# A change to a kernel

A Trainium2 kernel in raw Bass. Each change is traced through the code before it is run; then its result is given, and at the end why.

## The inputs

The reference program's inputs, by name, type and shape:

~~~text
x: float32 [2, 1024, 2048]
ctx_4096: float32 [2, 2048, 2048]
L0_xattn_x1_scale: float32 [1]
L0_xattn_x1_zp: float32 [1]
L0_xattn_x2_scale: float32 [1]
L0_xattn_x2_zp: float32 [1]
L0_ffn_weight_q3: int8 [131072, 12]
L0_ffn_weight_norm: float32 [131072, 1]
L0_ffn_bias: float32 [2048]
~~~

## The kernel

This version passes the check below. Parts that the changes do not touch are left out, as marked.

~~~python
import concourse.bass as bass
from concourse import mybir
from contextlib import ExitStack
P = 128
B, M, D = 2, 1024, 2048
N = 512
NC = D // N
T = D // P
RT = M // P
NT = B * RT
I = 4
G = NT // I
H1 = B * NC * RT // I
# ... lines 14 to 19 left out
NEWTON = 3
XL = 7 + 3 * NEWTON
COPIES = 32
YL = 7 + 3 * NEWTON
UNITS = T // 2
WPREP = 3
DVE_SUMS = WPREP + 1
def build(nc, x, ctx, s1, z1, s2, z2, wq, wn, bias, out):
# ... lines 28 to 32 left out
    x_rows = x.rearrange("b m n -> (b m) n")
    out_rows = out.rearrange("b m n -> (b m) n")
    x1_rows = nc.dram_tensor("x1_scratch", [NT * P, D], fp32, kind="Internal").ap()
    stack = ExitStack()
    with stack:
        def sb(name, shape, dt):
            return stack.enter_context(nc.sbuf_tensor(name, shape, dt))
        def sem(name):
            return stack.enter_context(nc.semaphore(name))
        W = sb("W", [P, NC, 2, T, N], fp16)
        u2 = W[:, 1]
        def u1T_rows(b, r, half):
            rows_ = W[:, NC - 1 - b].rearrange("p a t n -> p (a t n)")
            if half is None:
                return rows_[:, bass.ds(r * D, D)]
            return rows_[:, bass.ds(r * D + half * (D // 2), D // 2)]
        yT = sb("yT", [P, I, 2, T, P], fp16)
        ctx_in = yT[:, :].rearrange("p i a t m -> p (i a t m)").bitcast(fp32).rearrange(
            "p (a n) -> p a n", a=4)
        x_in = W[:, 0].rearrange("p a t n -> p (a t n)").bitcast(fp32).rearrange("p (a n) -> p a n", a=4)
        y0_in = W[:, NC - 1].rearrange("p a t n -> p (a t n)").bitcast(fp32).rearrange("p (a n) -> p a n", a=I)
        full = sb("full", [P, D], fp32)
# ... lines 55 to 57 left out
        rows = sb("rows", [P, 2, D], fp16)
        resid = sb("resid", [P, I, N], fp32)
        misc = sb("misc", [P, D], fp32)
        shift = misc[0:2 * COPIES, 0:N // 2].bitcast(fp16)
        colpart = misc[:, N:2 * N].bitcast(fp16).rearrange("p (j n) -> p j n", j=2)
        coltmp = misc[:, 2 * N:4 * N].bitcast(fp16).rearrange("p (j n) -> p j n", j=4)
        scratch = sb("scratch", [P, 5 * N], fp32)
        words = scratch[:, 0:2 * N].bitcast(i32).rearrange("p (a n) -> p a n", a=2)
        bytes_in = scratch[:, 0:2 * N].bitcast(u8)[:, 0:NC * BYTES].rearrange(
            "p (o k) -> p o k", o=NC)
        norms_all = scratch[:, 0:2 * N]
        wtmp = scratch[:, 2 * N:5 * N]
        y_in = [full[:, :], scratch[:, 0:D]]
        wf = wtmp[:, 0:2 * N].rearrange("p (a n) -> p a n", a=2)
# ... lines 72 to 74 left out
        scaled = wtmp[:, 2 * N:3 * N]
        bytes_h = wtmp.bitcast(fp16)[:, 0:NC * BYTES].rearrange("p (o k) -> p o k", o=NC)
        norms_in = norms_all[:, 3 * D // 8:D // 2].rearrange("p (o k) -> p o k", o=NC)
        norms_2 = sb("norms_2", [P, NC, P], fp32)
        ident_h = sb("ident_h", [P, P], fp16)
        ident_f = sb("ident_f", [P, P], fp32)
        ones_h = sb("ones_h", [P, P], fp16)
        par = sb("par", [P, 4], fp32)
        drv = sb("drv", [P, 16], fp32)
        inv1, inv2, c1, c2, d1, d2, s12, d1c, s12d2, kd1, amax, gmax, wexp, wscale = (
# ... lines 85 to 92 stand in the diff
        rowsum = sb("rowsum", [P, NT], fp32)
        rowadd = sb("rowadd", [P, NT], fp32)
        acc = [stack.enter_context(nc.psum_tensor(f"acc{i}", [P, N], fp32)) for i in range(I)]
        tpA = stack.enter_context(nc.psum_tensor("tpA", [P, 2 * N], fp16))
        tpB = stack.enter_context(nc.psum_tensor("tpB", [P, 2 * N], fp16))
        tp = [tpA, tpB]
        psC = stack.enter_context(nc.psum_tensor("psC", [P, N], fp32))
        tpW = stack.enter_context(nc.psum_tensor("tpW", [P, 2 * N], fp16))
        tpy = [tpA[:, :], tpB[:, :], psC[:, :].bitcast(fp16), tpW[:, :]]
        sums = tpW[:, 0:2 * NT].bitcast(fp32)
# ... lines 103 to 106 left out
        x_loaded = [sem(f"x_loaded{j}") for j in range(4)]
        resid_loaded = [sem(f"resid_loaded{i}") for i in range(I)]
        stored = [sem(f"stored{i}") for i in range(I)]
        y0_loaded = [sem(f"y0_loaded{i}") for i in range(I)]
        x1_loaded = [sem(f"x1_loaded{j}") for j in range(2)]
# ... lines 112 to 127 left out
        xstat_link = sem("xstat_link")
        x_rounded = sem("x_rounded")
        u1_ready = sem("u1_ready")
        u1T_done = sem("u1T_done")
        u1T_ready = sem("u1T_ready")
        rowsum_done = sem("rowsum_done")
        rowsum_ready = sem("rowsum_ready")
# ... lines 135 to 141 stand in the diff
        y_ready = sem("y_ready")
        yl_ready = sem("yl_ready")
        yT_done = sem("yT_done")
        yT_ready = sem("yT_ready")
        norms2_ready = sem("norms2_ready")
# ... lines 147 to 157 left out
        def tiles_before(h, i):
            return I * h + i + 1
        @block.sync
        def _(sp):
            def load_resid(h, i):
                if h < H1:
                    s, j = h // 2, h % 2
                    n, c = RT * (s // NC) + I * j + i, s % NC
                    src = x_rows[n * P:(n + 1) * P, c * N:(c + 1) * N]
                else:
                    g, c = (h - H1) // NC, (h - H1) % NC
# ... lines 169 to 176 stand in the diff
                    load_resid(h, 3)
                elif h + 1 < H1 + G * NC:
                    load_resid(h + 1, i - 1)
            def store_x1(h, i):
                s, j = h // 2, h % 2
                n, c = RT * (s // NC) + I * j + i, s % NC
                sp.wait_ge(tile_done, tiles_before(h, i))
                sp.dma_start(x1_rows[n * P:(n + 1) * P, c * N:(c + 1) * N], resid[:, i]).then_inc(stored[i], 16)
            def load_y0(i):
                if i == 0:
                    sp.wait_ge(acc_ready, RT * NC)
                    for n in range(I):
                        sp.wait_ge(stored[n], 16 * RT)
                sp.dma_start(y0_in[:, i], x1_rows[i * P:(i + 1) * P, :]).then_inc(y0_loaded[i], 16)
            def load_x1(g, i):
                y = g * I + i
                if isinstance(g, int) and g == 1 and i < 2:
                    sp.wait_ge(wl_ready, NC * UNITS)
                else:
                    sp.wait_ge(yl_ready, y - 1)
                sp.dma_start(y_in[i % 2], x1_rows[bass.ds(y * P, P), :]).then_inc(x1_loaded[i % 2], 16)
            def load_weights(c):
                if isinstance(c, int) and c == 0:
                    sp.wait_ge(amax_ready, 1)
                else:
                    sp.wait_ge(code_link, 16 * c)
                sp.dma_start(bytes_in, wq_chunks[:, bass.ds(c * NC, NC), :]).then_inc(bytes_loaded, 16)
                sp.dma_start(norms_in[:, :, :], wn_chunks[:, bass.ds(c * NC, NC), :]).then_inc(norms_loaded, 16)
            wq_chunks = wq.rearrange("g b -> (g b)").rearrange("(o p k) -> p o k", p=P, k=BYTES // 4).bitcast(u8)
            wn_chunks = wn.rearrange("g b -> (g b)").rearrange("(o p k) -> p o k", p=P, k=D // GROUP)
            for n, v in enumerate((s1, z1, s2, z2)):
                sp.dma_start(par[:, n:n + 1], v.partition_broadcast(P)).then_inc(par_loaded, 16)
            for pair in range(2):
                for slot in (2 * pair, 2 * pair + 1):
                    sp.dma_start(x_in[:, slot], x_rows[slot * P:(slot + 1) * P, :]).then_inc(x_loaded[slot], 16)
                for v in (2 * pair, 2 * pair + 1):
                    slot = (v + 2) % 4
                    sp.dma_start(ctx_in[:, slot].rearrange("p (t n) -> p t n", t=4),
                                 ctx[0, v * 4 * P:(v + 1) * 4 * P, 0:N].rearrange("(t p) n -> p t n", p=P)
                                 ).then_inc(ctx_loaded[slot], 16)
            def next_x(m):
                sp.wait_ge(x_rounded, m - 3)
                sp.dma_start(x_in[:, m % 4], x_rows[m * P:(m + 1) * P, :]).then_inc(x_loaded[m % 4], 16)
# ... lines 220 to 225 left out
            for v in (4, 5):
                sp.wait_ge(ctx_rounded, v - 3)
                sp.dma_start(ctx_in[:, v - 2].rearrange("p (t n) -> p t n", t=4),
                             ctx[0, (v - 4) * 4 * P:(v - 3) * 4 * P, N:2 * N].rearrange("(t p) n -> p t n", p=P)
                             ).then_inc(ctx_loaded[v - 2], 16)
            load_resid(0, 2)
            sp.dma_start(norms_all.rearrange("p (o k) -> p o k", k=D // GROUP), wn_chunks).then_inc(normsall_loaded, 16)
            for h in range(H1):
                if h == 3:
                    load_weights(0)
# ... lines 236 to 249 stand in the diff
                        load_x1(1, 1)
                    if i == I - 1 and weights:
                        load_weights(c + 2)
                    sp.wait_ge(tile_done, h * I + (i + 1))
                    sp.dma_start(out_rows[bass.ds((g * I + i) * P, P), bass.ds(c * N, N)], resid[:, i]).then_inc(stored[i], 16)
                    if i == 0:
                        n, cc, j, hh = g * I + 3, c, 3, h
                    elif last_c:
                        n, cc, j, hh = g * I + (I + i - 1), 0, i - 1, h + 1
                    else:
                        n, cc, j, hh = g * I + (i - 1), c + 1, i - 1, h + 1
# ... lines 261 to 268 stand in the diff
            step2(0, NC - 1, True, False)
            with sp.Fori(1, G - 1) as g:
                load_x1(g + 1, 0)
                load_x1(g + 1, 1)
                with sp.Fori(0, NC - 1) as c:
                    step2(g, c, False, False)
                step2(g, NC - 1, True, False)
            with sp.Fori(0, NC - 1) as c:
                step2(G - 1, c, False, True)
            step2(G - 1, NC - 1, True, True)
            for i in range(I):
                sp.wait_ge(stored[i], 16 * (H1 + G * NC))
        @block.gpsimd
        def _(pool):
# ... lines 283 to 286 left out
            for m in (ident_h, ident_f):
                pool.affine_select(out=m[:, :], in_=m[:, :], compare_op=ALU.not_equal, fill=1.0, base=0,
                                   pattern=[[-1, P]], channel_multiplier=1).then_inc(const_set, 1)
            pool.wait_ge(amax_ready, 1)
            pool.partition_all_reduce(gmax, amax, P, bass.bass_isa.ReduceOp.max).then_inc(gmax_ready, 1)
        @block.scalar
        def _(act):
            def load_ctx(v):
                b, c, q = v // 16, v // 4 % NC, v % 4
                load_ctx_at(2 + v % 2, b * D + q * 4 * P, c * N)
            def load_ctx_at(slot, row, col):
# ... lines 298 to 308 stand in the diff
                    slot = (v + 2) % 4
                    act.wait_ge(ctx_loaded[slot], 16)
                else:
                    slot = 2 + a
                    act.wait_ge(ctx_loaded[slot], vp * 16)
                if not (isinstance(v, int) and v == 0):
# ... lines 315 to 322 stand in the diff
                act.activation(x_q, x_in[:, slot], ACT.Relu, bias=small[:, 6, a:a + 1],
                               scale=small[:, 5, a:a + 1]).then_inc(x_rounded, 1)
                if load is not None:
                    act.wait_ge(x_rounded, m + 1)
                    load_x(load, a)
            def transposed_x(pair, slot, b):
                m = pair * 2 + slot
                for a in range(2):
                    act.wait_ge(u1T_done, m * 2 + (a + 1))
                    act.activation(u1T_rows(b, m - RT * b, a), tp[a][:, :], ACT.Copy).then_inc(u1T_ready, 1)
# ... lines 333 to 335 left out
            def weights_prep(c):
# ... lines 337 to 340 left out
                for w, (bank, half) in enumerate(((tpB, 0), (tpW, 1))):
                    act.activation(words[:, w].bitcast(fp32), bank[:, half * N:(half + 1) * N], ACT.Copy,
                                   scale=65536.0).then_inc(top_ready, 1)
            def weights_high(n, c, t, src):
                act.wait_ge(wf_ready, n + 1)
                act.activation(W[:, c, 0, bass.ds(t, 2), :], src, ACT.Copy).then_inc(wh_ready, 1)
            def y_high(g, i):
                y = g * I + i
                if isinstance(g, int) and g == 0:
                    src = y0_in[:, i]
                    act.wait_ge(y0_loaded[i], 16)
# ... lines 352 to 358 stand in the diff
                else:
                    act.wait_ge(u1T_done, 2 * NT)
                act.activation(rows[:, 0], src, ACT.Identity, bias=small[:, 6, i:i + 1],
                               scale=small[:, 5, i:i + 1]).then_inc(yh_ready, 1)
            def transposed_y(y, i, part):
# ... lines 364 to 376 left out
            round_x(0, 0, None)
            round_ctx(0, 1)
            round_x(0, 1, None)
            transposed_x(0, 0, 0)
            transposed_x(0, 1, 0)
            round_x(1, 0, None)
            round_ctx(1, 0)
            round_x(1, 1, None)
            round_ctx(1, 1)
            shift_rows(0)
            transposed_x(1, 0, 0)
            transposed_x(1, 1, 0)
            round_x(2, 0, 4)
# ... lines 390 to 405 stand in the diff
                    h = j + 2 * s
                    def ctx_step(a):
                        round_ctx(h + 2, a)
                        if isinstance(j, int):
                            if h + 3 >= 2 * B * NC:
# ... lines 411 to 414 left out
                        act.wait_ge(ctx_rounded, h * 2 + (a + 5))
                        row = [b * D + q * 4 * P for b, q in ((now // NC, 2 + a), (nxt // NC, a))]
                        col = [n % NC * N for n in (now, nxt)]
                        load_ctx_at(2 + a, j * (row[1] - row[0]) + row[0] if now != nxt else row[(h + 3) % 2 == 0],
                                    j * (col[1] - col[0]) + col[0])
# ... lines 420 to 432 stand in the diff
                        n = j + 2 * (s - WPREP)
                        weights_high(n, 0, n * 2, wf)
                if s in (1, 2, B * NC - 2):
                    for j in range(2):
                        step(j)
# ... lines 438 to 440 left out
            shift_rows(B * NC - 1)
            act.wait_ge(shift_ready, B * NC)
            act.wait_ge(ctx_rounded, 4 * B * NC)
# ... lines 444 to 448 left out
            def next_group(g):
                y_high(g + 1, 0)
                for i in range(I):
                    act.wait_ge(acc_ready, g * (I * NC) + (I * (H1 + NC - 1) + i + 1))
# ... lines 453 to 461 left out
            act.wait_ge(acc_ready, I * H1)
# ... lines 463 to 465 left out
                chunk_high(c)
            next_group(0)
            with act.Fori(1, G - 1) as g:
                next_group(g)
# ... lines 470 to 477 stand in the diff
                    TT(t, y, y, ALU.mult).then_inc(signal, 1)
                    dve.wait_ge(signal, base + (3 * k + 2))
                    STT(t, t, -0.5, v, ALU.mult, ALU.mult).then_inc(signal, 1)
                    dve.wait_ge(signal, base + (3 * k + 3))
# ... lines 482 to 493 stand in the diff
                    last.then_inc(xstat_link, 1)
            def x_scale(pair):
                base = pair * XL
                if not (isinstance(pair, int) and pair == 0):
                    dve.wait_ge(x_rounded, pair * 2)
                dve.wait_ge(xstat_link, base + 1)
                nc.vector.memset(small[:, 4, :], EPS)
                for a in range(2):
                    last = nc.vector.bn_aggr(mv_x[:, a, :], bn_x[:, a].rearrange("p c k -> p (c k)"))
                last.then_inc(xstat_link, 1)
# ... lines 504 to 510 stand in the diff
                dve.wait_ge(xstat_link, base + (6 + 3 * NEWTON))
                TS(small[:, 6, 0:2], small[:, 3, 0:2], -1.0, par[:, 1:2], ALU.mult, ALU.add).then_inc(xstat_link, 1)
            def take_x(pair, slot):
                m = pair * 2 + slot
                dve.wait_ge(x_rounded, m + 1)
                if not (isinstance(m, int) and m < 2):
                    dve.wait_ge(u1T_done, m * 2 - 2)
                TS(rows[:, slot], x_q, 255.0, c1, ALU.min, ALU.subtract).then_inc(u1_ready, 1)
            def take_ctx(vp, slot, s, q):
                dve.wait_ge(ctx_rounded, vp * 2 + (slot + 1))
                if s >= 2:
                    dve.wait_ge(acc_ready, RT * (s - 1))
                TS(u2[:, s % 2, bass.ds(q * 4, 4), :], ctx_q.rearrange("p (t n) -> p t n", t=4),
                   255.0, c2, ALU.min, ALU.subtract).then_inc(u2_ready, 1)
            def sum_ctx(s, j):
                n = j + 2 * (s - DVE_SUMS)
                dve.wait_ge(u2_ready, s * 4 + (j * 2 + 2))
                if not (isinstance(n, int) and n == 0):
                    dve.wait_ge(colpart_ready, n)
                TT(coltmp, u2[:, s % 2, bass.ds(j * 8, 4), :], u2[:, s % 2, bass.ds(j * 8 + 4, 4), :],
                   ALU.add).then_inc(col_link, 1)
                dve.wait_ge(col_link, n * 2 + 1)
                TT(coltmp[:, 0:2], coltmp[:, 0:2], coltmp[:, 2:4], ALU.add).then_inc(col_link, 1)
# ... lines 534 to 536 left out
                TT(colpart[:, j, :], coltmp[:, 0], coltmp[:, 1], ALU.add).then_inc(colpart_ready, 1)
            def shift_low(s):
                low = slice(COPIES, 2 * COPIES)
                dve.wait_ge(shift_high, s + 1)
                STT(shift[low], psC[low, :], d1c[low], shift[low], ALU.mult, ALU.subtract).then_inc(shift_ready, 1)
# ... lines 542 to 576 stand in the diff
                src = y0_in[:, i] if isinstance(g, int) and g == 0 else y_in[i % 2]
                TS(src, src, small[:, 5, i:i + 1], small[:, 6, i:i + 1], ALU.mult, ALU.add).then_inc(y_ready, 1)
                dve.wait_ge(y_ready, y + 1)
                if not (isinstance(y, int) and y == 0):
                    dve.wait_ge(yT_done, y * 4)
                TT(rows[:, 1], src, rows[:, 0], ALU.subtract).then_inc(yl_ready, 1)
            def weights_in(c):
                dve.wait_ge(norms_loaded, c * 16 + 16)
                if not (isinstance(c, int) and c == 0):
                    dve.wait_ge(normsT_done, c)
                nc.vector.tensor_copy(
                    norms_2[:, :, :].rearrange("p o (k two) -> p (o k) two", two=2),
                    norms_in[:, :, :].rearrange("p o k -> p (o k)").unsqueeze(2).to_broadcast(
                        [P, NC * D // GROUP, 2])).then_inc(norms2_ready, 1)
                dve.wait_ge(bytes_loaded, c * 16 + 16)
                if not (isinstance(c, int) and c == 0):
                    dve.wait_ge(wl_ready, c * UNITS)
                nc.vector.tensor_copy(bytes_h, bytes_in).then_inc(bytesh_ready, 1)
            def weights_words(c):
                for w, (mid, low) in enumerate(((tpA[:, N:2 * N], tpA[:, 0:N]), (tpW[:, 0:N], tpB[:, N:2 * N]))):
                    dve.wait_ge(top_ready, c * 2 + 2)
                    wordf = words[:, w].bitcast(fp32)
                    STT(wordf, mid, 256.0, wordf, ALU.mult, ALU.add).then_inc(word_link, 1)
                    dve.wait_ge(word_link, c * 4 + (2 * w + 1))
                    STT(words[:, w], low, 1.0, wordf, ALU.mult, ALU.add).then_inc(word_link, 1)
            def weights_unit(n, c, word):
                dve.wait_ge(word_link, c * 4 + 4)
                if not (isinstance(n, int) and n == 0):
                    dve.wait_ge(wl_ready, n)
                    dve.wait_ge(code_link, n * 2)
                TS(codes[:, 0], words[:, word], 7, None, ALU.bitwise_and)
                TS(codes[:, 1], words[:, word], 3, 7, ALU.logical_shift_right, ALU.bitwise_and).then_inc(code_link, 1)
                dve.wait_ge(code_link, n * 2 + 1)
                TS(words[:, word], words[:, word], 6, None, ALU.logical_shift_right).then_inc(code_link, 1)
                dve.wait_ge(scaled_ready, c + 1)
                STT(wf, codes, -3.5, scaled.unsqueeze(1).to_broadcast([P, 2, N]), ALU.add, ALU.mult).then_inc(wf_ready, 1)
            def weights_low(n, c, t, src):
                dve.wait_ge(wh_ready, n + 1)
                TT(W[:, c, 1, bass.ds(t, 2), :], src, W[:, c, 0, bass.ds(t, 2), :], ALU.subtract).then_inc(wl_ready, 1)
            def weights_unit2(c, u):
# ... lines 617 to 620 left out
                for k in range(2):
                    last = TS(codes2[:, a, k], words[:, word], 3 * (t + k), 7, ALU.logical_shift_right, ALU.bitwise_and)
                last.then_inc(code_link, 2)
# ... lines 624 to 626 left out
                STT(wf2[:, a], codes2[:, a], -3.5, scaled.unsqueeze(1).to_broadcast([P, 2, N]),
                    ALU.add, ALU.mult).then_inc(wf_ready, 1)
# ... lines 629 to 636 left out
            link(TT(s12, par[:, 0:1], par[:, 2:3], ALU.mult))
            for c_, z_ in ((c1, par[:, 1:2]), (c2, par[:, 3:4])):
                link(TS(c_, z_, 0.0, 255.0, ALU.max, ALU.min))
                link(TS(c_, c_, ROUND, None, ALU.add))
                link(TS(c_, c_, ROUND, None, ALU.subtract))
            TT(d2, c2, par[:, 3:4], ALU.subtract)
            link(TT(d1, c1, par[:, 1:2], ALU.subtract))
            TS(kd1, d1, float(D), None, ALU.mult)
            TT(s12d2, s12, d2, ALU.mult)
            TS(d1c, d1, 1.0 / COPIES, None, ALU.mult).then_inc(drv_ready, 1)
            dve.wait_ge(drv_ready, 1)
            x_partial(0, 0)
            x_partial(0, 1)
            x_scale(0)
            take_ctx(0, 0, 0, 0)
            take_x(0, 0)
            x_partial(1, 0)
            take_ctx(0, 1, 0, 1)
            take_x(0, 1)
            x_partial(1, 1)
            x_scale(1)
            take_x(1, 0)
            take_ctx(1, 0, 0, 2)
            x_partial(2, 0)
            take_x(1, 1)
            x_partial(2, 1)
            take_ctx(1, 1, 0, 3)
            x_scale(2)
            for s in range(B * NC):
                b, c = s // NC, s % NC
                shift_low(s)
                if s == WPREP:
                    weights_words(0)
                if s == NC + 1:
                    row_sums(1)
# ... lines 672 to 678 stand in the diff
                        take_x(2, 0)
                        tile(1)
                        x_partial(3, 0)
                        take_x(2, 1)
                        x_partial(3, 1)
# ... lines 684 to 735 stand in the diff
                                weights_in(1)
# ... lines 737 to 750 stand in the diff
                    nc.vector.tensor_reduce(out=amax, in_=norms_all, axis=AX.X, op=ALU.max,
                                            apply_absolute_value=True).then_inc(amax_ready, 1)
                if s == 1:
                    dve.wait_ge(gmax_ready, 1)
                    TS(wexp, gmax, 2.0 ** -100, 2.0 ** 100, ALU.max, ALU.min).then_inc(wscale_link, 1)
                    dve.wait_ge(wscale_link, 1)
                    TS(wexp.bitcast(i32), wexp.bitcast(i32), 0x7F800000, None, ALU.bitwise_and).then_inc(wscale_link, 1)
# ... lines 758 to 760 left out
                    TS(wscale, wscale, 2.0 / 7.0, None, ALU.mult).then_inc(wscale_link, 2)
            dve.wait_ge(rowsum_ready, B)
            TS(rowadd[:, :], rowsum[:, :], kd1, s12d2, ALU.add, ALU.mult).then_inc(rowadd_link, 1)
            dve.wait_ge(rowadd_link, 1)
            dve.wait_ge(bias_loaded, 16)
            def residual(h, i, n, c):
                dve.wait_ge(resid_loaded[i], h * 16 + 16)
                STT(resid[:, i], resid[:, i], rowadd[:, bass.ds(n, 1)], misc[:, bass.ds(c * N, N)],
                    ALU.add, ALU.add).then_inc(resid_ready, 1)
            def finish_out(h, i):
                dve.wait_ge(resid_ready, (h - H1) * I + (i + 1))
                dve.wait_ge(acc_ready, h * I + (i + 1))
                STT(resid[:, i], acc[i][:, :], wexp, resid[:, i], ALU.mult, ALU.add).then_inc(tile_done, 1)
            def step2(g, c):
                h = g * NC + c + H1
                for i in range(I):
                    residual(h, i, g * I + i, c)
# ... lines 778 to 788 stand in the diff
                for u in range(UNITS):
                    weights_unit2(c, u)
                    if u > 0:
                        weights_low(c * UNITS + (UNITS + u - 1), c + 1, 2 * (u - 1), wf2[:, (u - 1) % 2])
# ... lines 793 to 796 left out
                weights_low(c * UNITS + (2 * UNITS - 1), c + 1, 2 * (UNITS - 1), wf2[:, 1])
                residual(h, I - 1, I - 1, c)
            with dve.Fori(0, NC - 2) as c:
                chunk_step(c)
# ... lines 801 to 813 stand in the diff
            with dve.Fori(0, NC) as c:
                step2(G - 1, c)
        @block.tensor
        def _(pe):
            def transpose_x(pair, slot):
                m = pair * 2 + slot
                pe.wait_ge(u1_ready, m + 1)
                for a in range(2):
                    if not (isinstance(m, int) and m == 0):
                        pe.wait_ge(u1T_ready, m * 2 + (a - 1))
                    for t in range(T // 2):
                        k = a * T // 2 + t
                        last = nc.tensor.transpose(tp[a][:, t * P:(t + 1) * P],
                                                   rows[:, slot, k * P:(k + 1) * P], ident_h[:, :])
                    last.then_inc(u1T_done, 1)
            def transpose_y(y):
                for part, ready in enumerate((yh_ready, yl_ready)):
                    pe.wait_ge(ready, y + 1)
                    for a in range(2):
                        if not (isinstance(y, int) and y == 0):
                            pe.wait_ge(yT_ready, y * 4 + (2 * part + a - 3))
                        for t in range(T // 2):
                            k = a * T // 2 + t
                            last = nc.tensor.transpose(tpy[2 * part + a][:, t * P:(t + 1) * P],
                                                       rows[:, part, k:D:T], ident_h[:, :])
                        last.then_inc(yT_done, 1)
            def transpose_weights(c):
                pe.wait_ge(norms2_ready, c + 1)
                for o in range(NC):
                    last = nc.tensor.transpose(psC[:, o * P:(o + 1) * P], norms_2[:, o, :], ident_f[:, :])
                last.then_inc(normsT_done, 1)
                pe.wait_ge(bytesh_ready, c + 1)
                for k in range(BP):
                    bank, half = ((tpA, 0), (tpA, 1), (tpB, 0), (tpB, 1), (tpW, 0), (tpW, 1))[k]
                    for o in range(NC):
                        last = nc.tensor.transpose(bank[:, half * N + o * P:half * N + (o + 1) * P],
                                                   bytes_h[:, o, k:BYTES:BP], ident_h[:, :])
                last.then_inc(bytesT_done, 1)
            def sum_slices(s, q0, q1):
                if s > 0:
                    pe.wait_ge(shift_ready, s)
                if s == WPREP:
                    pe.wait_ge(scaled_ready, 1)
                for t in range(4 * q0, 4 * q1):
                    last = nc.tensor.matmul(psC[:, :], ones_h[:, :], u2[:, s % 2, t, :], start=(t == 0), stop=(t == T - 1))
                if q1 == 4:
                    last.then_inc(colsum_done, 1)
            def sum_columns(s):
                pe.wait_ge(colpart_ready, 2 * (s - DVE_SUMS + 1))
                pe.wait_ge(shift_ready, s)
                for j in range(2):
                    last = nc.tensor.matmul(psC[:, :], ones_h[:, :], colpart[:, j, :], start=(j == 0), stop=(j == 1))
                last.then_inc(colsum_done, 1)
# ... lines 867 to 870 left out
            def finish1(i, s, r):
                pe.wait_ge(shift_ready, s + 1)
                nc.tensor.matmul(acc[i][:, :], ones_h[0:2 * COPIES, :], shift, start=False, stop=True).then_inc(acc_ready, 1)
                if s % NC == 0:
                    b = s // NC
                    for t in range(T):
                        last = nc.tensor.matmul(sums[:, bass.ds(RT * b + r, 1)], u1T_rows(b, r, None)[:, t * P:(t + 1) * P],
                                                ones_h[:, 0:1], start=(t == 0), stop=(t == T - 1))
                    last.then_inc(rowsum_done, 1)
            def product1(h, i, s, j):
                b = s // NC
                if s % NC == 0:
                    pe.wait_ge(u1T_ready, (j * I + (RT * b + i + 1)) * 2)
                if not (isinstance(h, int) and h == 0):
                    pe.wait_ge(tile_done, h * I + (i + 1 - I))
# ... lines 886 to 890 left out
            def product2(h, i, y, c, first):
                if first:
                    pe.wait_ge(yT_ready, y * 4 + 4)
                pe.wait_ge(tile_done, h * I + (i + 1 - I))
                for t in range(T):
# ... lines 896 to 899 left out
                    last = nc.tensor.matmul(acc[i][:, :], yl, wh, start=False, stop=(t == T - 1))
                last.then_inc(acc_ready, 1)
# ... lines 902 to 922 left out
            for s in range(1, B * NC):
# ... lines 924 to 930 left out
                def step(j):
                    h = j + 2 * s
                    for i in range(I):
                        if s == WPREP - 1 and j == 1 and i == I - 1:
                            pe.wait_ge(shift_ready, WPREP)
                            pe.wait_ge(u1T_ready, 2 * NT)
# ... lines 937 to 944 stand in the diff
                                pe.wait_ge(shift_ready, B * NC)
                            transpose_y(j * 2 + i // 2)
                if s in (1, 2, B * NC - 1):
                    for j in range(2):
# ... lines 949 to 952 left out
            def step2(g, c, first=False):
                for i in range(I):
                    product2(g * NC + c + H1, i, g * I + i, c, first)
            def last_step2(g):
                for i in range(I):
                    product2(g * NC + (H1 + NC - 1), i, g * I + i, NC - 1, False)
                    transpose_y(g * I + (I + i))
            def chunk_products(c):
                pe.wait_ge(wl_ready, c * UNITS + UNITS)
                for i in range(I):
                    product2(c + H1, i, i, c, True)
# ... lines 964 to 983 left out
def kernel(**inputs):
# ... lines 985 to 996 left out
    args.append(nc.dram_tensor("out_0", (B, M, D), _mybir.dt.float32, kind="ExternalOutput").ap())
# ... lines 998 to 1000 left out
~~~

## The check

Each version is built for the chip and then run in the instruction-level simulator with its race detector on. The run must end, and the outputs must be finite and agree with the reference within bounds. A version can fail by a data race, a semaphore race, a deadlock, NaN or inf, wrong values, a read of memory that it has not written, or a refusal by the build. The simulator fills memory that was never written with NaN and refuses most reads of bytes that still belong to an earlier tile.

## Change 1, to the kernel above

~~~diff
--- before.py
+++ after.py
@@ -85,8 +85,7 @@
             drv[:, n:n + 1] for n in range(14))
         warm = drv[:, 15:16]
         bn_x = sb("bn_x", [P, 2, NC, 6], fp32)
-        bn_1 = sb("bn_1", [P, NT, NC, 6], fp32)
-        bn_g = sb("bn_g", [P, I, NC * 6], fp32)
+        bn_1 = sb("bn_1", [P, I, NC, 6], fp32)
         mv_x = sb("mv_x", [P, 2, 2], fp32)
         mv_1 = sb("mv_1", [P, I, 2], fp32)
         small = sb("small", [P, 8, I], fp32)
@@ -135,7 +134,6 @@
         acc_ready = sem("acc_ready")
         resid_ready = sem("resid_ready")
         tile_done = sem("tile_done")
-        stats_done = sem("stats_done")
         rowadd_link = sem("rowadd_link")
         ystat_link = sem("ystat_link")
         yh_ready = sem("yh_ready")
@@ -169,8 +167,6 @@
                     src = x1_rows[(I * g + i) * P:(I * g + i + 1) * P, c * N:(c + 1) * N]
                 if h > 0:
                     sp.wait_ge(stored[i], 16 * h)
-                    if h <= H1:
-                        sp.wait_ge(stats_done, tiles_before(h - 1, i))
                 sp.dma_start(resid[:, i], src).then_inc(resid_loaded[i], 16)
             def load_ahead(h, i):
                 if i == 0:
@@ -236,14 +232,16 @@
                 for i in range(I):
                     store_x1(h, i)
                     load_ahead(h, i)
-                    if i == I - 1 and H1 - 2 - I <= h < H1 - 2:
-                        load_y0(h - (H1 - 2 - I))
+                    if i % 2 == 1 and h in (2 * NC, 2 * NC + 1):
+                        load_y0(2 * (h - 2 * NC) + i // 2)
                     if i == 1 and h == H1 - 2:
                         load_weights(1)
             sp.wait_ge(acc_ready, I * H1)
             sp.dma_start(misc[:, :], bias.partition_broadcast(P)).then_inc(bias_loaded, 16)
             def step2(g, c, last_c, last_g, weights=False):
                 h = g * NC + c + H1
+                if last_c and not last_g:
+                    load_x1(g + 1, 2)
                 for i in range(I):
                     if i == I - 1 and isinstance(g, int) and g == 0 and isinstance(c, int) and c == NC - 2:
                         load_x1(1, 0)
@@ -261,8 +259,8 @@
                     if not (last_g and last_c and i > 0):
                         sp.wait_ge(stored[j], hh * 16)
                         sp.dma_start(resid[:, j], x1_rows[bass.ds(n * P, P), bass.ds(cc * N, N)]).then_inc(resid_loaded[j], 16)
-                    if last_c and not last_g and i < I - 2:
-                        load_x1(g + 1, i + 2)
+                    if last_c and not last_g and i == 0:
+                        load_x1(g + 1, 3)
             with sp.Fori(0, NC - 2) as c:
                 step2(0, c, False, False, True)
             step2(0, NC - 2, False, False)
@@ -298,11 +296,9 @@
                 src = ctx_rows[bass.ds(row, 4 * P), bass.ds(col, N)]
                 act.dma_start(ctx_in[:, slot].rearrange("p (t n) -> p t n", t=4),
                               src.rearrange("(t p) n -> p t n", p=P)).then_inc(ctx_loaded[slot], 16)
-            def x_slot(pair, a):
-                return 2 * (pair % 2) + a if isinstance(pair, int) and pair < 4 else a
             def load_x(pair, a):
-                slot = x_slot(pair, a)
-                act.dma_start(x_in[:, slot], x_rows[bass.ds((pair * 2 + a) * P, P), :]).then_inc(x_loaded[slot], 16)
+                slot = 2 * (pair % 2) + a
+                act.dma_start(x_in[:, slot], x_rows[(pair * 2 + a) * P:(pair * 2 + a + 1) * P, :]).then_inc(x_loaded[slot], 16)
             def round_ctx(vp, a):
                 v = vp * 2 + a
                 if isinstance(vp, int) and vp < 2:
@@ -315,8 +311,8 @@
                     act.wait_ge(u2_ready, v)
                 act.activation(ctx_q, ctx_in[:, slot], ACT.Relu, bias=par[:, 3:4], scale=inv2).then_inc(ctx_rounded, 1)
             def round_x(pair, a, load):
-                m, slot = pair * 2 + a, x_slot(pair, a)
-                act.wait_ge(x_loaded[slot], 16 * (pair // 2 + 1) if isinstance(pair, int) and pair < 4 else pair * 16 - 16)
+                m, slot = pair * 2 + a, 2 * (pair % 2) + a
+                act.wait_ge(x_loaded[slot], 16 * (pair // 2 + 1))
                 act.wait_ge(xstat_link, pair * XL + XL)
                 if not (isinstance(m, int) and m == 0):
                     act.wait_ge(u1_ready, m)
@@ -352,7 +348,10 @@
                 else:
                     src = y_in[i % 2]
                     act.wait_ge(x1_loaded[i % 2], g * 32 + (16 * (i // 2) - 16))
-                act.wait_ge(ystat_link, g * YL + YL)
+                if isinstance(g, int) and g == 0:
+                    act.wait_ge(ystat_link, YL)
+                else:
+                    act.wait_ge(ystat_link, y * YL - 2 * YL)
                 if not (isinstance(y, int) and y == 0):
                     act.wait_ge(yT_done, y * 4 - 2)
                     act.wait_ge(yl_ready, y)
@@ -390,16 +389,16 @@
             round_x(2, 1, 4)
             transposed_x(2, 0, 0)
             transposed_x(2, 1, 0)
-            round_x(3, 0, None)
-            round_x(3, 1, None)
+            round_x(3, 0, 5)
+            round_x(3, 1, 5)
             ctx_unit(4)
             transposed_x(3, 0, 0)
             transposed_x(3, 1, 0)
             ctx_unit(5)
             ctx_unit(6)
+            round_x(4, 0, 6)
             ctx_unit(7)
-            round_x(4, 0, 5)
-            round_x(4, 1, 5)
+            round_x(4, 1, 6)
             for s in range(1, B * NC - 1):
                 shift_rows(s)
                 def step(j):
@@ -420,13 +419,14 @@
                     ctx_step(0)
                     if s in (1, 2):
                         transposed_x(h + 2, 0, 1)
+                        if h < 5:
+                            round_x(h + 3, 0, h + 5 if h < 3 else None)
                         transposed_x(h + 2, 1, 1)
-                    if s == B * NC - 2 and j == 0:
+                    if s == B * NC - 2 and j == 1:
                         y_high(0, 0)
                     ctx_step(1)
                     if s in (1, 2) and h < 5:
-                        for a in range(2):
-                            round_x(h + 3, a, h + 4 if h < 4 else None)
+                        round_x(h + 3, 1, h + 5 if h < 3 else None)
                     if s == 2 and j == 1:
                         weights_prep(0)
                     if s >= WPREP:
@@ -470,8 +470,8 @@
         @block.vector
         def _(dve):
             TS, TT, STT = nc.vector.tensor_scalar, nc.vector.tensor_tensor, nc.vector.scalar_tensor_tensor
-            def rsqrt(n, signal, base):
-                v, y, t = small[:, 0, 0:n], small[:, 1, 0:n], small[:, 2, 0:n]
+            def rsqrt(cols, signal, base):
+                v, y, t = small[:, 0, cols], small[:, 1, cols], small[:, 2, cols]
                 TS(y.bitcast(i32), v.bitcast(i32), -0.5, RSQRT_SEED, ALU.mult, ALU.add).then_inc(signal, 1)
                 for k in range(NEWTON):
                     dve.wait_ge(signal, base + (3 * k + 1))
@@ -482,12 +482,8 @@
                     STT(y, t, 1.5, y, ALU.add, ALU.mult).then_inc(signal, 1)
                 dve.wait_ge(signal, base + (3 * NEWTON + 1))
             def x_partial(pair, a):
-                if isinstance(pair, int) and pair < 4:
-                    slot = 2 * (pair % 2) + a
-                    dve.wait_ge(x_loaded[slot], 16 * (pair // 2 + 1))
-                else:
-                    slot = a
-                    dve.wait_ge(x_loaded[slot], pair * 16 - 16)
+                slot = 2 * (pair % 2) + a
+                dve.wait_ge(x_loaded[slot], 16 * (pair // 2 + 1))
                 for c in range(NC):
                     last = nc.vector.bn_stats(bn_x[:, a, c, :], x_in[:, slot, c * N:(c + 1) * N])
                 if a == 1:
@@ -504,7 +500,7 @@
                 dve.wait_ge(xstat_link, base + 2)
                 TT(small[:, 0, 0:2], mv_x[:, :, 1], small[:, 4, 0:2], ALU.add).then_inc(xstat_link, 1)
                 dve.wait_ge(xstat_link, base + 3)
-                rsqrt(2, xstat_link, base + 3)
+                rsqrt(slice(0, 2), xstat_link, base + 3)
                 TS(small[:, 5, 0:2], small[:, 1, 0:2], inv1, None, ALU.mult).then_inc(xstat_link, 1)
                 dve.wait_ge(xstat_link, base + (5 + 3 * NEWTON))
                 TT(small[:, 3, 0:2], mv_x[:, :, 0], small[:, 5, 0:2], ALU.mult).then_inc(xstat_link, 1)
@@ -542,35 +538,34 @@
             def row_sums(b):
                 dve.wait_ge(rowsum_done, RT * (b + 1))
                 nc.vector.tensor_copy(rowsum[:, RT * b:RT * (b + 1)], sums[:, RT * b:RT * (b + 1)]).then_inc(rowsum_ready, 1)
-            def finish_x1(h, i, n, c):
+            def finish_x1(h, i):
                 dve.wait_ge(resid_loaded[i], h * 16 + 16)
                 dve.wait_ge(acc_ready, h * I + (i + 1))
                 STT(resid[:, i], acc[i][:, :], s12, resid[:, i], ALU.mult, ALU.add).then_inc(tile_done, 1)
-                dve.wait_ge(tile_done, h * I + (i + 1))
-                nc.vector.bn_stats(bn_1[:, n, c, :], resid[:, i]).then_inc(stats_done, 1)
-            def y_stats(g):
-                base = g * YL
-                if isinstance(g, int) and g == 0:
-                    dve.wait_ge(stats_done, RT * NC)
-                    dve.wait_ge(x_rounded, NT)
-                else:
-                    dve.wait_ge(y_ready, g * I)
-                nc.vector.tensor_copy(bn_g[:, :, :], bn_1[:, bass.ds(g * I, I)].rearrange(
-                    "p i c k -> p i (c k)")).then_inc(ystat_link, 1)
+            def y_partial(src, i, last_one):
+                for c in range(NC):
+                    last = nc.vector.bn_stats(bn_1[:, i, c, :], src[:, c * N:(c + 1) * N])
+                if last_one:
+                    last.then_inc(ystat_link, 1)
+            def y_scale(tiles, base):
+                cols = slice(tiles[0], tiles[-1] + 1)
                 dve.wait_ge(ystat_link, base + 1)
                 nc.vector.memset(small[:, 4, :], EPS)
-                for i in range(I):
-                    last = nc.vector.bn_aggr(mv_1[:, i, :], bn_g[:, i, :])
+                for i in tiles:
+                    last = nc.vector.bn_aggr(mv_1[:, i, :], bn_1[:, i].rearrange("p c k -> p (c k)"))
                 last.then_inc(ystat_link, 1)
                 dve.wait_ge(ystat_link, base + 2)
-                TT(small[:, 0, :], mv_1[:, :, 1], small[:, 4, :], ALU.add).then_inc(ystat_link, 1)
+                TT(small[:, 0, cols], mv_1[:, cols, 1], small[:, 4, cols], ALU.add).then_inc(ystat_link, 1)
                 dve.wait_ge(ystat_link, base + 3)
-                rsqrt(I, ystat_link, base + 3)
-                TT(small[:, 3, :], mv_1[:, :, 0], small[:, 1, :], ALU.mult).then_inc(ystat_link, 1)
-                nc.vector.tensor_copy(small[:, 5, :], small[:, 1, :]).then_inc(ystat_link, 1)
+                rsqrt(cols, ystat_link, base + 3)
+                TT(small[:, 3, cols], mv_1[:, cols, 0], small[:, 1, cols], ALU.mult).then_inc(ystat_link, 1)
+                nc.vector.tensor_copy(small[:, 5, cols], small[:, 1, cols]).then_inc(ystat_link, 1)
                 dve.wait_ge(ystat_link, base + (6 + 3 * NEWTON))
-                TS(small[:, 6, :], small[:, 3, :], -1.0, None, ALU.mult).then_inc(ystat_link, 1)
-                dve.wait_ge(ystat_link, base + YL)
+                TS(small[:, 6, cols], small[:, 3, cols], -1.0, None, ALU.mult).then_inc(ystat_link, 1)
+            def y_stats(g, i):
+                dve.wait_ge(x1_loaded[i % 2], g * 32 + (16 * (i // 2) - 16))
+                y_partial(y_in[i % 2], i, True)
+                y_scale((i,), g * (I * YL) + (i - 3) * YL)
             def take_y(g, i):
                 y = g * I + i
                 dve.wait_ge(yh_ready, y + 1)
@@ -672,7 +667,7 @@
                 def step(j):
                     h = j + 2 * s
                     def tile(i):
-                        finish_x1(h, i, j * I + (RT * b + i), c)
+                        finish_x1(h, i)
                     n = j + 2 * (s - WPREP)
                     if s == 0 and j == 0:
                         tile(0)
@@ -684,52 +679,63 @@
                         x_scale(3)
                         tile(2)
                         take_x(3, 0)
+                        x_partial(4, 0)
                         tile(3)
                         take_x(3, 1)
                         take_ctx(2, 0, 1, 0)
+                        x_partial(4, 1)
+                        x_scale(4)
                     elif s == 0:
                         tile(0)
                         take_ctx(2, 1, 1, 1)
-                        x_partial(4, 0)
                         tile(1)
                         take_ctx(3, 0, 1, 2)
-                        x_partial(4, 1)
+                        take_x(4, 0)
                         take_ctx(3, 1, 1, 3)
                         tile(2)
-                        x_scale(4)
+                        x_partial(5, 0)
+                        take_x(4, 1)
+                        x_partial(5, 1)
                         tile(3)
-                        take_x(4, 0)
-                        take_x(4, 1)
+                        x_scale(5)
                     elif s in (1, 2):
                         tile(0)
                         take_ctx(h + 2, 0, s + 1, j * 2)
+                        if h == 5:
+                            weights_in(0)
+                        if h < 4:
+                            x_partial(h + 4, 0)
+                        tile(1)
                         if h < 5:
-                            x_partial(h + 3, 0)
-                        else:
-                            weights_in(0)
-                        tile(1)
+                            take_x(h + 3, 0)
                         take_ctx(h + 2, 1, s + 1, j * 2 + 1)
-                        if h < 5:
-                            x_partial(h + 3, 1)
-                            x_scale(h + 3)
+                        if h < 4:
+                            x_partial(h + 4, 1)
                         tile(2)
                         if h < 5:
-                            take_x(h + 3, 0)
+                            take_x(h + 3, 1)
                         tile(3)
-                        if h < 5:
-                            take_x(h + 3, 1)
+                        if h < 4:
+                            x_scale(h + 4)
                     elif s < B * NC - 1:
                         tile(0)
                         take_ctx(h + 2, 0, s + 1, j * 2)
+                        if s == NC + 1:
+                            for i in (2 * j, 2 * j + 1):
+                                dve.wait_ge(y0_loaded[i], 16)
+                                y_partial(y0_in[:, i], i, i == I - 1)
                         tile(1)
                         take_ctx(h + 2, 1, s + 1, j * 2 + 1)
                         sum_ctx(s + 1, j)
-                        if s == B * NC - 2 and j == 0:
-                            take_y(0, 0)
                         tile(2)
                         weights_unit(n, 0, (s - WPREP) // 2)
                         tile(3)
                         weights_low(n, 0, n * 2, wf)
+                        if s == B * NC - 2:
+                            if j == 0:
+                                y_scale(range(I), 0)
+                            else:
+                                take_y(0, 0)
                     else:
                         for i in range(I):
                             if j == 1 and i == 1:
@@ -737,14 +743,12 @@
                             tile(i)
                             if i % 2 == 0 and 2 * j + i // 2 < I - 1:
                                 take_y(0, 2 * j + i // 2 + 1)
-                if s < WPREP or s >= B * NC - 2:
+                if s < WPREP or s > NC:
                     for j in range(2):
                         step(j)
                 else:
                     with dve.Fori(0, 2) as j:
                         step(j)
-                if s == B * NC - 3:
-                    y_stats(0)
                 if s == 0:
                     row_sums(0)
                     dve.wait_ge(normsall_loaded, 16)
@@ -778,11 +782,14 @@
                     finish_out(h, i)
             def last_step2(g):
                 h = g * NC + (H1 + NC - 1)
+                y_stats(g + 1, 2)
                 for i in range(I):
                     residual(h, i, g * I + i, NC - 1)
                     finish_out(h, i)
                     if i < I - 1:
                         take_y(g + 1, i + 1)
+                    if i == 1:
+                        y_stats(g + 1, 3)
             def chunk_step(c):
                 h = c + H1
                 weights_words(c + 1)
@@ -801,13 +808,15 @@
                 weights_in(c + 2)
                 finish_out(c + H1, I - 1)
             chunk_step(NC - 2)
-            y_stats(1)
+            y_stats(1, 0)
             finish_out(NC - 2 + H1, I - 1)
             take_y(1, 0)
+            y_stats(1, 1)
             last_step2(0)
             with dve.Fori(1, G - 1) as g:
-                y_stats(g + 1)
+                y_stats(g + 1, 0)
                 take_y(g + 1, 0)
+                y_stats(g + 1, 1)
                 with dve.Fori(0, NC - 1) as c:
                     step2(g, c)
                 last_step2(g)
@@ -937,8 +946,8 @@
                             pe.wait_ge(rowsum_ready, 1)
                             transpose_weights(0)
                         product1(h, i, s, j)
-                        if s in (1, 2) and i in (1, 2):
-                            transpose_x(h + 2, i - 1)
+                        if s in (1, 2) and i < 2:
+                            transpose_x(h + 2, i)
                         if s == B * NC - 1 and i in (0, 2):
                             if i == 0 and j == 0:
                                 pe.wait_ge(rowsum_ready, B)
~~~

### Trace

1. Hunks in order.
   - `bn_1` shrinks to [P,4,4,6]; `bn_g` and `stats_done` go, with the `stats_done` wait in `load_resid`.
   - SP: `load_y0` moves to h = 8, 9. `load_x1(g+1,2)` moves to the head of the last-column step, and `load_x1(g+1,3)` to its i = 0.
   - ACT: x pairs use slot `2*(pair%2)+a` throughout. `round_x` runs about one pair earlier. `y_high` gets per-tile `ystat_link` values and `y_high(0,0)` moves to j = 1.
   - DVE: `rsqrt` takes columns; `x_partial` follows the slots; `finish_x1` loses `bn_stats`; `y_partial`, `y_scale` and `y_stats(g,i)` are new; the s loop is reordered; s = 5 becomes a Python loop; step 2 calls are split.
   - PE: `transpose_x(h+2, i)` runs at i = 0, 1.

   Constants: NC=4, RT=8, NT=16, G=4, H1=16, XL=YL=16.

2. Removed `stats_done` wait. It kept a reload of `resid[:, i]` from passing `bn_stats`, which no longer reads `resid`. The remaining reader is the store, covered by `sp.wait_ge(stored[i], 16 * h)`. Closed.

3. x slots: do loads and counts agree? Slot 0 holds pairs 0, 2, 4, 6 and slot 2 holds pairs 1, 3, 5, 7. The wait `16 * (pair // 2 + 1)` gives 16, 32, 48, 64. Pairs 4, 5, 6, 7 are loaded by ACT after `round_x` of 2, 3, 4, 5: `round_x(3, a, 5)`, `round_x(4, a, 6)`, then at h=2 `round_x(5, a, 7)`; h=3 and 4 pass None. Each is loaded once. The load waits `x_rounded >= m+1`, and that rounding waited for `xstat_link`, so DVE's read of the slot is over too. The SP lines that issue `next_x` are left out; the formula for pairs 2, 3 is the old one.

4. Does anything else own W[:,0] slots 2, 3 (`W[:,0,1]`) now that they live longer? `weights_low` writes there from s=3 on DVE. Pair 7 is last read by ACT in `round_x(7,1)`, and DVE waited `x_rounded >= 16` in `take_x(7,1)` at h=4. ACT's `weights_high` writes slots 0, 1, read by ACT's own earlier rounding and by `x_partial(6,·)`, which that rounding waited for; `weights_high` waits for `wf_ready`, which DVE raises only after `take_x(7,1)` waited `x_rounded >= 16`, so the rounding is over. Left-out aliases cannot be judged.

5. Does the s=0 order hang? At h=0 DVE runs `take_x(3,0)`, `x_partial(4,0)` (loaded after `round_x(2,0)`), `take_x(3,1)`, `take_ctx(2,0)`, then `x_scale(4)` waiting `x_rounded >= 8`. ACT has by then run `round_x(3,1)`, needing u1_ready 7. At h=1 `take_x(4,0)` needs u1T_done 14 and `take_x(4,1)` 16. ACT runs both pair-3 `transposed_x` before `ctx_unit(5)`, and that ctx feeds `take_ctx(2,1)` earlier at h=1, so 16 is already met. `round_x(4,0)` needs u1_ready 8 and xstat 80, both done; `round_x(4,1)` needs u1_ready 9, from `take_x(4,0)`, which does not depend on it. No cycle.

6. h=2: PE runs product 0, then `transpose_x(4,0)` (u1_ready 9 is met), product 1, then `transpose_x(4,1)`. ACT: ctx (4,0), `transposed_x(4,0)`, `round_x(5,0)` needing xstat 96 (`x_scale(5)` at h=1) and u1_ready 10. DVE's `take_x(5,0)` after tile(1) needs u1T_done 18, from the transpose before product 1. `take_ctx(4,1)` needs ctx_rounded 10, after `transposed_x(4,1)`. `take_x(5,1)` needs 20, met. h=3 repeats with `x_partial(7,0)` waiting x_loaded[2] 64, loaded after `round_x(5,0)`. At h=4 pair 7 is rounded and taken, and at h=5 transposed and `weights_in(0)` issued. Every wait points backwards.

7. Early `load_y0`: does it overwrite u1T of batch 0, the same W[:,3]? `sp.wait_ge(acc_ready, RT * NC)` = 32 covers h=0..7; the Trainium skill says MATMULs complete in program order, so earlier row-sum matmuls on PE are also over. Batch 1 uses W[:,2]. The source rows 0..3 were stored at h=0, 2, 4, 6. Could a pending h=8 store fill the `stored >= 128` count? `load_resid(8, i)` has already waited 128 for every i, including `load_resid(8,3)` at h=8, i=0, so the count was settled before. Calls: h=8 gives 0, 1; h=9 gives 2, 3, each once.

8. Statistics of group 0. s=5 runs in Python since 5 > NC, so `y0_loaded[i]` indexes are integers. h=10 reads tiles 0, 1 and h=11 tiles 2, 3, all issued by SP before h=10's stores. Tile 3 raises ystat_link to 1. `y_scale(range(I), 0)` at s=6, j=0 waits 1, then 2, 3, 13, 15 and ends at 16. The removed `x_rounded >= NT` wait guarded `small`; `take_x(7,1)` on DVE already waited 16.

9. `y_high(0,0)` at s=6, j=1 waits 16. DVE's j=0 needs only ACT's j=0 work: `weights_low(6)` needs wh_ready 7, issued at ACT's end of j=0. ACT's `round_ctx(15,0)` needs u2_ready 30, from `take_ctx(14,1)`. DVE's `take_y(0,0)` closes j=1, and PE first needs it at s=7.

10. Step 2 values. `y_stats(1,0)`: base 64-48=16, ending at 32; `y_high` for y=4 waits 4·16-32=32. y=5: 48, y=6: 64, y=7: 80. `y_stats(2,0)`: base 128-48=80, y=8 waits 96. The counts run on without gaps. x1_loaded[0] waits: (1,0) 16, (1,2) 32, (2,0) 48, matching the loads in order.

11. Hang at the group border? SP loads (1,0), (1,1) after wl_ready 32, before waiting for tile (18,3). DVE: `y_stats(1,0)`, `finish_out`, `take_y(1,0)`, `y_stats(1,1)`, then `y_stats(1,2)`. SP meanwhile stores (18,3), reloads resid, and `load_x1(1,2)` waits yl_ready 5, from `take_y(1,0)`. `load_x1(1,3)` at i=0 waits yl_ready 6, from `take_y(1,1)` after `finish_out(19,0)`; ACT's `y_high(1,1)` has ystat 48 by then. Resid tiles 19/1, 19/2, 19/3 are loaded before that point, so DVE reaches `y_stats(1,3)` at i=1, and `y_high(1,3)` waits 80 from it. At g=1, `load_x1(2,0)` waits 7 and `load_x1(2,1)` waits 8; both are produced in `last_step2(0)`. g=2 shifts by four.

12. Are `small` columns raced? `y_stats(g+1,i)` writes column i in rows 0..3, 5, 6; ACT last read it in `y_high(g,i)`, which `take_y(g,i)` on DVE waited for. The memset covers only row 4, which DVE alone uses. `y_in[0]` is overwritten after `take_y`'s final read, through yl_ready. `mv_1[:, cols, 1]` is a [P,1] slice, legal. SBUF use falls.

13. Forecast: no fault follows from the printed lines. The riskiest new access is the early y0 DMA over W[:,3], closed by `sp.wait_ge(acc_ready, RT * NC)`; next is the slot 2, 3 reuse, closed by the `x_rounded` waits. What remains is in left-out aliases and PE lines. The version should pass.

Verdict before the run: it passes the check (chance of passing: 87 in 100).

### Result

The version passed the check.

## Why change 1 passed

A near version deadlocked:

~~~text
DeadlockException: Deadlock detected!
simulate(): machine quiescent with 13 timeline(s) still parked — deadlock:
  Core 0: DVE waits for SP, SP waits for DVE.
  The program has branches, so an instruction said to be still to come may never run.
  Core 0: DVE is stuck at I-2384 (BNStats, kernel.py:547): y0_loaded0 (Sem119) is 0 and must be >= 16. SP I-223 (DMACopy, kernel.py:186) would add 16, but comes 4 instructions after I-215, where SP is stuck.
  Core 0: SP is stuck at I-215 (DMACopy, kernel.py:180): tile_done (Sem150) is 33 and must be >= 34. DVE I-2395 (TensorScalarPtr, kernel.py:544) would add 1, but comes 9 instructions after I-2384, where DVE is stuck; 50 
~~~

From that version to this one:

~~~diff
--- before.py
+++ after.py
@@ -721,5 +721,5 @@
                         tile(0)
                         take_ctx(h + 2, 0, s + 1, j * 2)
-                        if s == NC:
+                        if s == NC + 1:
                             for i in (2 * j, 2 * j + 1):
                                 dve.wait_ge(y0_loaded[i], 16)
@@ -744,5 +744,5 @@
                             if i % 2 == 0 and 2 * j + i // 2 < I - 1:
                                 take_y(0, 2 * j + i // 2 + 1)
-                if s < WPREP or s == NC or s >= B * NC - 2:
+                if s < WPREP or s > NC:
                     for j in range(2):
                         step(j)
~~~

The easiest place to break was the new DVE wait `dve.wait_ge(y0_loaded[i], 16)`, which sits between `tile(0)` and `tile(1)` of a step. SP issues those loads only behind tiles that DVE itself finishes: `load_y0(0)` and `load_y0(1)` follow the stores of tiles 1 and 3 at h = 8, and `load_y0(2)` and `load_y0(3)` follow the same tiles at h = 9.

The line that keeps it right is `if s == NC + 1:`. At h = 10 and 11 the loads depend on `tile_done` of at most 40, and DVE stands at 41 after `tile(0)` of h = 10.

The near version had `s == NC`. At h = 8 DVE stopped after `tile(0)` with `tile_done` 33. SP needed 34 for `store_x1(8, 1)`, and `load_y0(0)` came behind it on the same queue. The message names exactly this: I-2384 waits for `y0_loaded0`, I-215 waits for `tile_done`. The tile-2 wait at h = 9 would stall alike (37 against 38; not run).

The condition `s > NC` unrolls s = 5, so `y0_loaded[i]` and `i == I - 1` get Python integers.

The rule comes from the code and the message: an in-order engine must not wait for a load that another queue places behind that engine's own later work.

On a chip. No chip run of this version is shown, and a pass in the simulator leaves that open.

The trace in hindsight. The forecast was right. Step 8 decided it: h = 10 and 11 read tiles "all issued by SP before h=10's stores", and s = 5 is unrolled. That is the order whose absence stopped the near version, though step 13 ranked the W[:,3] overwrite as riskier and step 8 never wrote out the `tile_done` values, 40 needed and 41 reached. One clause is false: step 1 says that `round_x` runs about one pair earlier, but in the diff it is the loads of pairs 5 to 7 and `x_partial` of pairs 4 to 7 that move by a pair; of the roundings only the `a = 0` halves of pairs 4 to 7 move, by about one ctx unit. Steps 5 and 6 trace the printed order, so the forecast does not rest on it. Step 3 left `next_x` for pairs 2 and 3 open, step 4 left unseen aliases open, and step 5 relied on the left-out body of `ctx_unit`; the pass settles these for the simulator only.

To carry over. When a statistic moves from the producing tile to a reloaded copy, count which of the waiting engine's own tiles the load's queue must store first, and check that the wait stands after all of them.
